# A change to a kernel

A Trainium2 kernel in raw Bass. Each change is traced through the code before it is run; then its result is given, and at the end why.

## The inputs

From the reference program:

~~~python
kernel_name = 'mk_xattn_ffn_d4_seqx_r8_0d60da'
~~~

The reference program's inputs, by name, type and shape:

~~~text
x: float32 [16, 56, 128]
ctx_1024: float32 [16, 1500, 128]
mask_BxS2_bf1: bool [16, 1500]
mask_BxS2_bk0: bool [16, 1500]
L0_xattn_Wq: float32 [128, 128]
L0_xattn_bq: float32 [128]
L0_xattn_Wk: float32 [128, 128]
L0_xattn_bk: float32 [128]
L0_xattn_Wv: float32 [128, 128]
L0_xattn_bv: float32 [128]
L0_xattn_Wo: float32 [128, 128]
L0_xattn_bo: float32 [128]
L0_ffn_W1: float32 [512, 128]
L0_ffn_b1: float32 [512]
L0_ffn_W2: float32 [128, 512]
L0_ffn_b2: float32 [128]
L1_xattn_ln_x_g: float32 [128]
L1_xattn_ln_x_b: float32 [128]
L1_xattn_ln_l_g: float32 [128]
L1_xattn_ln_l_b: float32 [128]
L1_xattn_q_gamma: float32 [64]
L1_xattn_k_gamma: float32 [64]
L1_xattn_W_q: float32 [128, 128]
L1_xattn_W_kv: float32 [128, 256]
L1_xattn_W_out: float32 [128, 128]
L1_xattn_b_out: float32 [128]
L1_ffn_Wg: float32 [128, 8]
L1_ffn_bg: float32 [8]
L1_ffn_W1: float32 [8, 128, 512]
L1_ffn_b1: float32 [8, 512]
L1_ffn_W2: float32 [8, 512, 128]
L1_ffn_b2: float32 [8, 128]
L2_xattn_ln1_s: float32 [128]
L2_xattn_ln1_b: float32 [128]
L2_xattn_lnc_s: float32 [128]
L2_xattn_lnc_b: float32 [128]
L2_xattn_Wq: float32 [128, 1024]
L2_xattn_Wkv: float32 [128, 2048]
L2_xattn_null_kv: float32 [2, 64]
L2_xattn_Wo: float32 [1024, 128]
L2_xattn_lno_s: float32 [128]
L2_xattn_lno_b: float32 [128]
L2_ffn_router_w: float32 [128, 8]
L2_ffn_router_b: float32 [8]
L2_ffn_w1: float32 [8, 128, 256]
L2_ffn_b1: float32 [8, 256]
L2_ffn_w2: float32 [8, 256, 128]
L2_ffn_b2: float32 [8, 128]
L3_xattn_Wq: float32 [128, 128]
L3_xattn_Wk: float32 [128, 128]
L3_xattn_Wv: float32 [128, 128]
L3_xattn_Wo: float32 [128, 128]
L3_xattn_bo: float32 [128]
L3_ffn_W_fc: float32 [512, 128]
L3_ffn_ln_w: float32 [512]
L3_ffn_ln_b: float32 [512]
L3_ffn_W_proj: float32 [128, 512]
~~~

## The kernel

This version passes the check below. Parts that the changes do not touch are left out, as marked.

~~~python
from collections import namedtuple
from contextlib import ExitStack
import concourse.bass as bass
from concourse import mybir
from concourse.alu_op_type import AluOpType as ALU
F32 = mybir.dt.float32
U8 = mybir.dt.uint8
BF16 = mybir.dt.bfloat16
ACT = mybir.ActivationFunctionType
AX = mybir.AxisListType
P = 128
B, Q, S2 = 16, 56, 1500
TOK = B * Q
TT = 2 * Q
NTT = TOK // TT
CH, NCH = 125, 12
HALF = 4 * TT
BANK = 512
FLT_MAX = 3.4028234663852886e38
# ... lines 20 to 35 left out
        sb = lambda name, shape, dt=F32: ctx.enter_context(nc.sbuf_tensor(name, shape, dt))
        self.nc = nc
        self.xT = sb("xT", [P, TOK])
        self.xnT = sb("xnT", [P, TOK])
        self.xn = sb("xn", [TT, NTT, P])
        self.stats = sb("stats", [TT, NTT, 6])
# ... lines 42 to 47 left out
        self.ctx_mv = sb("ctx_mv", [CH, B, NCH, 2])
        self.ident = self.const[:, C_ID:C_ID + P]
    def v(self, name, k=0, rows=P):
        c = Vectors.at[name] + k
        return self.vec[0:rows, c:c + 1]
def semaphores(ctx, nc, prefix, names):
    s = namedtuple("Semaphores", names)(*(nc.alloc_semaphore(name=prefix + n) for n in names.split()))
    ctx.callback(clear_semaphores, nc, list(s))
    return s
# ... lines 57 to 66 left out
LN_SEMS = "ln_tok ln_var ln_rstd ln_norm ln_feat ln_done"
# ... lines 68 to 89 left out
def ln_dve(dve, k, s, ps, link, eps, scale=None, bias=None, feature_major=True, meanwhile=None):
    nc = k.nc
    src = lambda t: ps[0:TT, t // 4, (t % 4) * P:(t % 4 + 1) * P]
# ... lines 93 to 133 left out
        self.last = [x for x in steps if x[1] not in {p[1] for p in prep}]
# ... lines 135 to 140 left out
    def before(self, kind, b, eng=None):
# ... lines 142 to 187 left out
KC = 12
LAST_CHUNK = S2 - P
LAST_TWICE = KC * P - S2
VW = 18
TWO_BF16_MINUS_ONES = -1.0058441162109375
RING = 4
class SmallHeadUnits:
# ... lines 195 to 198 left out
        self.units = list(self.prologue)
# ... lines 200 to 225 left out
    def filled(self, *what):
        return self.place[what] + 1
    def bank(self, *what):
        return 4 + self.place[what] % RING
    def emptied(self, *what):
        i = self.place[what]
        return self.units[i][3], self.count[i]
# ... lines 233 to 235 left out
def attention_16_small_heads(nc, k, name, src, scale, masked, weights=None):
    D, A = "D", "A"
    plan = SmallHeadUnits()
    NM = 1 if masked else 0
    NC = len(COMBOS)
    SROWS = 16 * NC + NM
    ROWS = SROWS + 2
# ... lines 243 to 245 left out
    with ExitStack() as ctx:
        sb = lambda n, shape, dt=F32: ctx.enter_context(nc.sbuf_tensor(name + n, shape, dt))
        PS = ctx.enter_context(nc.psum_tensor(name + "ps", [P, 8, BANK], F32))
# ... lines 249 to 252 left out
        ctx_loaded = (s.ctx_loaded0, s.ctx_loaded1, s.ctx_loaded2)
# ... lines 254 to 259 left out
        QS = sb("query_stack", [ROWS, 4, 4, TT], BF16)
        V = sb("values", [P, 2, KC * 8 * VW + 32 - VW])
        CT = sb("ctxT", [P, 3, S2])
        PT = sb("probsT", [P, 2, KC, 4, TT])
# ... lines 264 to 269 left out
        W = sb("w", [P, 6, P])
# ... lines 271 to 274 left out
        DUP = sb("not_twice", [P, 1])
# ... lines 276 to 278 left out
        if masked:
            MR = sb("mask", [P, 2, S2], U8)
# ... lines 281 to 283 left out
            BP = sb("bias_permuted", [P, 2])
# ... lines 285 to 299 left out
        def wait_emptied(eng, which):
            e, n = which
            eng.wait_ge(s.emptied_a if e == A else s.emptied_d, n)
# ... lines 303 to 313 left out
        def _(sp):
# ... lines 315 to 323 left out
            def stack(h):
                b, u = divmod(h, 2)
                slot = h % 4
                rows = slice(u, P, 2)
# ... lines 328 to 374 left out
        def _(pe):
# ... lines 376 to 391 left out
            def values(h, part):
# ... lines 393 to 542 left out
        def _(act):
            def empty(what, i, j, e):
                bank = plan.bank(what, i, j)
                act.wait_ge(s.filled, plan.filled(what, i, j))
                if what == "S":
                    h, tau = divmod(i, 4)
                    if h >= 2 and tau == 0 and j == 0:
                        act.wait_ge(s.pv_done, 4 * h - 4)
                    ins = nc.scalar.activation(PT[:, h % 2, 4 * j:4 * j + 4, tau, :],
                                               PS[:, bank, 0:HALF].rearrange("p (c n) -> p c n", c=4), ACT.Exp)
                elif what == "K":
                    if i >= 2:
                        act.wait_ge(s.parts_ready, NS * (i - 1))
                    to = KF[:, i % 2, j * 500:(j + 1) * 500]
                    if masked:
                        act.wait_ge(s.bias_ready, 1)
                        ins = nc.scalar.activation(to, PS[:, bank, 0:500], ACT.Identity, bias=BP[:, 1:2])
                    else:
                        ins = nc.scalar.copy(to, PS[:, bank, 0:500])
                elif what == "V":
                    if i >= 2:
                        act.wait_ge(s.pv_done, 8 * i - 8)
                    act.wait_ge(s.ones_ready, 4)
                    at = PS[:, bank, :].rearrange("p (c t n) -> p c t n", c=4, t=8)
                    to = columns(i % 2, slice(4 * j, 4 * j + 4))[:, :, :, 0:16]
                    if j < 2:
                        ins = nc.scalar.copy(to, at)
                    else:
                        act.wait_ge(s.dup_set, 3)
                        nc.scalar.copy(to[:, 0:3], at[:, 0:3])
                        ins = nc.scalar.mul(to[:, 3], at[:, 3], DUP[:])
                elif what == "M":
                    ins = nc.scalar.copy(QS[96:ROWS, i % 4].rearrange("p t n -> p (t n)"), PS[0:2 + NM, bank, 0:HALF])
                ins.then_inc(s.emptied_a, 1)
            def float_mask(b, thirds=range(3)):
                for j in thirds:
# ... lines 579 to 583 left out
                    nc.scalar.copy(MF[:, at], MR[:, b % 2, at]).then_inc(s.mask_float, 1)
            def key_high(b, thirds=range(3)):
                for j in thirds:
                    if masked:
                        act.wait_ge(s.keys_masked, b + 1)
                    else:
                        wait_emptied(act, plan.emptied("K", b, j))
# ... lines 591 to 594 left out
                    nc.scalar.copy(KP[:, b % 2, 0, at], KF[:, b % 2, at]).then_inc(s.hi_ready, 1)
            def copy_sums(h):
                act.wait_ge(s.pv_done, 4 * h + 4)
                if h >= 2:
                    wait_emptied(act, plan.emptied("R", h - 2, 0))
                nc.scalar.copy(OS[:, h % 2, :], PS[:, 3, h % 2 * TT:(h % 2 + 1) * TT]).then_inc(s.os_copied, 1)
            if masked:
                nc.scalar.copy(PI[:].rearrange("p (f t u) -> p f t u", u=2, t=4), halves_inner(k.ident)).then_inc(s.perm_ready, 1)
            act.wait_ge(s.w_loaded, 16)
# ... lines 604 to 606 left out
            nc.scalar.copy(WV[:].rearrange("p (t n) -> p t n", t=8),
                           W[:, 2:4, :].rearrange("p a (g n) -> p (a g) n", n=32)[:, :, 0:16]).then_inc(s.wv_ready, 1)
# ... lines 609 to 614 left out
            if masked:
                for h in range(2):
                    nc.scalar.activation(PS[:, h, 0:HALF], PS[:, h, 0:HALF], ACT.Identity, bias=BP[:, 0:1]).then_inc(s.biased, 1)
            act.wait_ge(s.scale_ready, 1)
            for h in range(2):
                if masked:
                    act.wait_ge(s.biased, h + 1)
                for j in range(2):
                    nc.scalar.mul(query_part(0, h)[:, :, j, :], projected(h), HS[:, j:j + 1]).then_inc(s.q0_ready, 1)
            act.wait_ge(s.parts_ready, 1)
            nc.scalar.copy(KP[:, 0, 1], KF[:, 0, :]).then_inc(s.parts_ready, 1)
            for h in range(2):
                act.wait_ge(s.rest_ready, 2 * h + 2)
                nc.scalar.copy(query_part(1, h), rest[:, h * B // 2:(h + 1) * B // 2]).then_inc(s.q1_ready, 1)
            nc.scalar.copy(IB[:], k.ident[0:TT, 0:TT]).then_inc(s.ident_ready, 1)
# ... lines 630 to 632 left out
            for h in range(2):
                for x in range(2):
                    nc.scalar.mul(WO[:, h, x, :], W[:, 4 + h, :], pair_mask[:, x:x + 1]).then_inc(s.out_w_ready, 1)
# ... lines 636 to 665 left out
        def _(dve):
            link = Chain(dve, s.dve_chain)
            def empty(what, i, j, e):
                bank = plan.bank(what, i, j)
                dve.wait_ge(s.filled, plan.filled(what, i, j))
                if what == "R":
                    link(nc.vector.reciprocal(PS[:, bank, 0:TT], PS[:, bank, 0:TT]))
                    nc.vector.tensor_tensor(Am[:, i % 2, :], OS[:, i % 2, :], PS[:, bank, 0:TT], ALU.mult
                                            ).then_inc(s.emptied_d, 1)
                elif what == "Y":
                    x = k.xT[:, i * Q:(i + 1) * Q]
                    nc.vector.scalar_tensor_tensor(x, PS[:, bank, 0:Q], bout[:], x, ALU.add, ALU.add
                                                   ).then_inc(s.emptied_d, 1)
# ... lines 679 to 695 left out
            if masked:
                dve.wait_ge(s.bias_pe, 1)
                nc.vector.tensor_copy(BP[:], PS[:, 3, 480:482]).then_inc(s.bias_ready, 1)
            nc.vector.tensor_scalar(HS[:], head_mask, scale, None, ALU.mult).then_inc(s.scale_ready, 1)
# ... lines 700 to 727 left out
class RingUnits:
    def __init__(self, units, first_bank, ring):
        self.units, self.first_bank, self.ring = units, first_bank, ring
# ... lines 731 to 736 left out
    def filled(self, *what):
        return self.place[what] + 1
    def bank(self, *what):
        return self.first_bank + self.place[what] % self.ring
    def emptied(self, *what):
        i = self.place[what]
        return self.units[i][3], self.count[i]
    def before(self, *what):
        i = self.place[what] - self.ring
        return (self.units[i][3], self.count[i]) if i >= 0 else None
def latent_units():
    keys = lambda b: [("K", b, j, "D") for j in range(3)]
    turned_keys = lambda b: [("T2", b, j, "ADA"[j]) for j in range(3)]
    units = keys(0) + turned_keys(0) + keys(1)
    for n in range(B):
        if n + 2 < B:
            units += keys(n + 2)
        if n:
# ... lines 755 to 761 stand in the diff
            units += [("Z", n - 1, 0, "D")]
    return RingUnits(units + [("O", B - 1, 0, "A"), ("Z", B - 1, 0, "D"), ("Y", 1, 0, "D")], 4, 4)
class LatentAhead:
    SEMS = "w_loaded ctx_loaded0 ctx_loaded1 ctx_loaded2 ctxt_loaded0 ctxt_loaded1 mask_loaded0 mask_loaded1"
    def __init__(self, ctx, nc, src):
        self.nc, self.src = nc, src
# ... lines 768 to 774 stand in the diff
        self.ctxt_loaded = (self.s.ctxt_loaded0, self.s.ctxt_loaded1)
# ... lines 776 to 782 stand in the diff
        sp.dma_start(self.MR[:, b % 2, :], self.src["mask_some"][b].partition_broadcast(TT)).then_inc(self.mask_loaded[b % 2], 16)
    def sync(self, sp):
        sp.dma_start(self.W[:], self.src["L1_attn_w"]).then_inc(self.s.w_loaded, 16)
        for b in range(2):
            self.load_raw(sp, b)
            self.load_turned(sp, b)
            self.load_mask(sp, b)
def latent_attention(nc, k, src, ahead):
    name, H, HD = "L1", 2, 64
    KEYS = S2 + Q
    KCOL = KEYS // 4
    REST = S2 - 3 * KCOL
    plan = latent_units()
# ... lines 796 to 804 stand in the diff
        GW = sb("w_scaled", [P, 2, P])
        WF = sb("w_centred", [P, P])
        GV = sb("w_values_scaled", [P, P])
        VT = sb("w_values_turned", [P, P])
        WVO = sb("w_values_out", [P, 2, H, P])
        CEN = sb("centring", [P, P])
        BB = sb("bias_spread", [P, CH])
        BK = sb("key_bias", [CH, P])
        BV = sb("value_bias", [P, 1])
# ... lines 814 to 820 stand in the diff
        MA = sb("maskadd", [TT, 2, KEYS])
        SM = sb("masked", [TT, KEYS])
        PR = sb("probs", [TT, KEYS])
        PT = sb("probsT", [CH, NCH + 1, TT])
        Qd = sb("queries", [P, B, H, Q])
        kT = sb("kT", [P, TOK])
# ... lines 827 to 834 stand in the diff
        ve = sb("ve", [CH, B, NCH])
        rs = sb("rs", [CH, B, NCH])
        ss = sb("ss", [CH, 24])
        rk = sb("rk", [CH, 24])
        ssum = sb("sums", [TT, 2])
# ... lines 840 to 845 stand in the diff
        def wait_emptied(eng, which):
            e, n = which
            eng.wait_ge(s.emptied_a if e == "A" else s.emptied_d, n)
        block = ctx.enter_context(nc.Block())
# ... lines 850 to 863 stand in the diff
                bank = plan.bank(what, b, j)
                if plan.before(what, b, j):
                    wait_emptied(pe, plan.before(what, b, j))
                if what == "K":
                    pe.wait_ge(ctxt_loaded[b % 2], 16 * (b // 2 + 1))
                    if b == 0 and j == 1:
                        pe.wait_ge(s.products_ready, 1)
# ... lines 871 to 873 left out
                elif what == "T2":
                    pe.wait_ge(s.k_normed, b + 1)
                    for i in range(4):
                        last = nc.tensor.transpose(PS[:, bank, i * CH:(i + 1) * CH], KN[:, 4 * j + i, :], k.ident[0:CH, 0:CH])
                elif what == "T3":
                    pe.wait_ge(s.exp_done, b + 1)
                    if j < 3:
                        for i in range(4):
                            c = 4 * j + i
                            last = nc.tensor.transpose(PS[0:CH, bank, i * TT:(i + 1) * TT], PR[:, c * CH:(c + 1) * CH],
                                                       k.ident[0:TT, 0:TT])
                    else:
                        last = nc.tensor.transpose(PS[0:Q, bank, 0:TT], PR[:, S2:KEYS], k.ident[0:TT, 0:TT])
# ... lines 887 to 895 stand in the diff
                    for x in range(2):
                        last = nc.tensor.transpose(PS[:, bank, x * TT:(x + 1) * TT], Z[:, x], k.ident[0:TT, 0:TT])
                elif what == "Y":
                    wait_emptied(pe, plan.emptied("Z", 8 * b + 7, 0))
                    for n in range(2 * H):
                        last = nc.tensor.matmul(PS[:, bank, 0:HALF], WVO[:, n // H, n % H, :],
                                                HT[:, n // H, n % H, b * HALF:(b + 1) * HALF], start=n == 0, stop=n == 2 * H - 1)
                last.then_inc(s.filled, 1)
            def scores(b, parts):
                if 0 in parts:
                    pe.wait_ge(s.max_done if b else s.lat_done, b if b else 1)
                    for j in range(1, 3):
                        wait_emptied(pe, plan.emptied("T2", b, j))
                q = Qd[:, b].rearrange("p h q -> p (h q)")
                for c in parts:
                    last = nc.tensor.matmul(PS[0:TT, c, 0:KCOL if c < 3 else REST], q,
                                            KT[:, c * KCOL:c * KCOL + (KCOL if c < 3 else REST)], start=True, stop=True)
                if 3 in parts:
                    last = nc.tensor.matmul(PS[0:TT, 3, REST:KCOL], q, kT[:, b * Q:(b + 1) * Q], start=True, stop=True)
                    last.then_inc(s.scores_filled, 1)
            ln_pe(pe, k, s, PS, feature_major=False)
            pe.wait_ge(s.fold_in, 1)
# ... lines 918 to 924 stand in the diff
            pe.wait_ge(s.turned_ready, 1)
            for x, values in enumerate((GV, VT)):
                for h in range(H):
# ... lines 928 to 933 stand in the diff
                    last = nc.tensor.matmul(PS[0:TT, 2 * w + t // 4, (t % 4) * P:(t % 4 + 1) * P],
                                            k.xnT[:, t * TT:(t + 1) * TT], W[:, w, :], start=True, stop=True)
                last.then_inc(s.qk_filled, 1)
            for j in range(3):
# ... lines 938 to 945 stand in the diff
            for w in range(2):
                for t in range(NTT):
                    last = nc.tensor.transpose(PS[:, 2 * w + t // 4, (t % 4) * TT:(t % 4 + 1) * TT],
                                               QK[:, w, t, :], k.ident[0:TT, 0:TT])
                last.then_inc(s.qk_turned, 1)
# ... lines 951 to 955 left out
            for n in range(B):
# ... lines 957 to 963 left out
                for j in range(4):
                    unit("T3", n, j)
# ... lines 966 to 968 left out
                if n:
                    unit("Z", n - 1, 0)
                if n + 1 < B:
                    scores(n + 1, range(4))
            unit("O", B - 1, 0)
            unit("Z", B - 1, 0)
            unit("Y", 1, 0)
        @block.gpsimd
# ... lines 977 to 983 stand in the diff
                nc.gpsimd.tensor_tensor(rs[:, b, :], ve[:, b, :], k.half_neg[0:CH, 0:NCH], ALU.pow).then_inc(s.rs_ready, 1)
            def key_norm(b):
                pool.wait_ge(s.ss_ready, b + 1)
                if b:
                    pool.wait_ge(s.k_normed, b)
                nc.gpsimd.tensor_tensor(rk[:], ss[:], k.half_neg[0:CH, 0:24], ALU.pow).then_inc(s.k_rms, 1)
                pool.wait_ge(s.k_rms, b + 1)
                if b:
                    pool.wait_ge(s.filled, plan.filled("T2", b - 1, 2))
                nc.gpsimd.tensor_tensor(by_head(KN[:]), by_head(K[:, b % 2]), rk[:].unsqueeze(2).to_broadcast([CH, 24, HD]),
# ... lines 994 to 996 left out
            pool.wait_ge(s.qk_ss, 1)
            nc.gpsimd.tensor_tensor(rq[:], ssq[:], k.half_neg[0:TT, 0:32], ALU.pow).then_inc(s.qk_rms, 1)
# ... lines 999 to 1008 left out
        def _(act):
            def empty(what, b, j):
                bank = plan.bank(what, b, j)
                act.wait_ge(s.filled, plan.filled(what, b, j))
                if what == "T2":
                    if b:
                        act.wait_ge(s.scores_filled, b)
                    ins = nc.scalar.copy(KT[:, 500 * j:500 * (j + 1)], PS[:, bank, 0:500])
# ... lines 1017 to 1038 stand in the diff
                    act.wait_ge(s.ss_ready, b)
                nc.scalar.activation(SQ[:], K[:, b % 2], ACT.Square).then_inc(s.squares, 1)
            def exp(n):
                act.wait_ge(s.max_done, n + 1)
                if n:
                    act.wait_ge(s.filled, plan.filled("T3", n - 1, 3))
                if n >= 2:
                    act.wait_ge(s.rinv_ready, n - 1)
                nc.scalar.activation(PR[:], SM[:], ACT.Exp, bias=nmax[:, n % 2:n % 2 + 1], scale=-1.0,
                                     accum_out=ssum[:, n % 2:n % 2 + 1]).then_inc(s.exp_done, 1)
            def mask(b):
                act.wait_ge(mask_loaded[b % 2], 16 * (b // 2 + 1))
                if b == 0:
                    act.wait_ge(s.constants, 1)
                if b >= 2:
                    act.wait_ge(s.max_done, b - 1)
                nc.scalar.activation(MA[:, b % 2, 0:S2], MR[:, b % 2, :], ACT.Identity, bias=BIG[0:TT], scale=-FLT_MAX
                                     ).then_inc(s.mask_ready, 1)
            act.wait_ge(s.qk_filled, 2)
            nc.scalar.copy(QK[:, 1].rearrange("p t n -> p (t n)"), PS[0:TT, 2:4, :].rearrange("p a n -> p (a n)")
                           ).then_inc(s.kk_copied, 1)
# ... lines 1060 to 1067 stand in the diff
                last = nc.scalar.copy(VL[:, 4 * n:4 * n + 4, :].rearrange("p a n -> p (a n)"), PS[0:Q, n, :])
            last.then_inc(s.vl_ready, 1)
            mask(0)
# ... lines 1071 to 1106 stand in the diff
                nc.vector.tensor_scalar(ve[:, b, :], k.ctx_mv[:, b, :, 1], 1e-5, None, ALU.add).then_inc(s.stats_ready, 1)
            def empty(what, b, j):
                bank = plan.bank(what, b, j)
# ... lines 1110 to 1120 stand in the diff
                        c = 4 * j + i
                        ins = nc.vector.scalar_tensor_tensor(K[:, b % 2, c, :], PS[0:CH, bank, i * P:(i + 1) * P],
                                                             rs[:, b, c:c + 1], BK[:], ALU.mult, ALU.add)
                elif what == "T2":
                    if b:
                        dve.wait_ge(s.scores_filled, b)
                    ins = nc.vector.tensor_copy(KT[:, 500 * j:500 * (j + 1)], PS[:, bank, 0:500])
                elif what == "T3":
# ... lines 1129 to 1135 stand in the diff
                    for x in range(2):
                        ins = nc.vector.tensor_copy(HT[:, x, :, b * Q:(b + 1) * Q],
# ... lines 1138 to 1144 stand in the diff
                if b:
                    dve.wait_ge(s.k_rms, b)
                link(nc.vector.tensor_reduce(ss[:], by_head(SQ[:]), AX.X, ALU.add))
                nc.vector.tensor_scalar(ss[:], ss[:], 1.0 / HD, 1e-16, ALU.mult, ALU.max).then_inc(s.ss_ready, 1)
            def maximum(b):
# ... lines 1150 to 1155 left out
            def meanwhile(n):
                if n == 0:
                    dve.wait_ge(ahead.s.w_loaded, 16)
                    nc.vector.tensor_scalar(GW[:], W[:, 1:3, :], k.v("L1_xg"), None, ALU.mult)
                    nc.vector.tensor_scalar(CEN[:], k.ident, -1.0 / P, None, ALU.add)
# ... lines 1161 to 1179 stand in the diff
            empty("K", 0, 0)
            empty("K", 0, 1)
            for w in range(2):
                dve.wait_ge(s.qk_squares, w + 1)
                last = nc.vector.tensor_reduce(ssq[:, 16 * w:16 * w + 16], qk_squares[w].rearrange("p (g d) -> p g d", d=HD),
                                               AX.X, ALU.add)
            link(last)
            nc.vector.tensor_scalar(ssq[:], ssq[:], 1.0 / HD, 1e-16, ALU.mult, ALU.max).then_inc(s.qk_ss, 1)
            empty("K", 0, 2)
            key_sums(0)
            stats(1)
            dve.wait_ge(s.qk_rms, 1)
            dve.wait_ge(s.kk_copied, 1)
            nc.vector.tensor_tensor(QK[:].rearrange("p w t (h d) -> p (w t h) d", h=2),
                                    QK[:].rearrange("p w t (h d) -> p (w t h) d", h=2),
                                    rq[:].unsqueeze(2).to_broadcast([TT, 32, HD]), ALU.mult).then_inc(s.qk_scaled, 1)
            dve.wait_ge(s.constants, 1)
            for half in range(2):
                dve.wait_ge(s.qk_turned, 1)
# ... lines 1199 to 1203 left out
            dve.wait_ge(s.qk_turned, 2)
            for half in range(2):
                last = nc.vector.tensor_copy(kT[:, half * HALF:(half + 1) * HALF], PS[:, 2 + half, 0:HALF])
            last.then_inc(s.lat_done, 1)
            empty("T2", 0, 1)
            maximum(0)
            for j in range(3):
                empty("K", 1, j)
            stats(2)
            key_sums(1)
            for n in range(B):
                if n:
                    maximum(n)
                if n + 2 < B:
                    for j in range(3):
# ... lines 1219 to 1224 stand in the diff
                    wait_emptied(dve, plan.emptied("O", n - 2, 0))
# ... lines 1226 to 1238 stand in the diff
NPR = 501
class WideAhead:
    SEMS = "w_loaded rows_loaded products scaled centred summed ve_ready spread"
    def __init__(self, ctx, nc, k, src):
        self.nc, self.k, self.src = nc, k, src
        self.s = semaphores(ctx, nc, "L2a", self.SEMS)
        sb = lambda n, shape, dt=F32: ctx.enter_context(nc.sbuf_tensor("L2" + n, shape, dt))
        H, HD = 16, 64
        self.QZ = sb("qz", [P, B, H * Q])
# ... lines 1248 to 1251 left out
        self.rs = sb("rs", [CH, B, NCH])
        self.W = self.WORK[0:HD].rearrange("p a b n -> p (a b) n").rearrange("p m (h n) -> p m h n", h=H)
        self.products = self.QZ[0:HD].rearrange("p b n -> p (b n)")[:, 0:2 * H * P].rearrange("p (m h n) -> p m h n", m=2, h=H)
    def sync(self, sp):
        s = self.s
        for n in (1, 2, 0, 3):
            sp.dma_start(self.W[:, n], self.src["L2_attn_w"][:, n]).then_inc(s.w_loaded, 16)
# ... lines 1259 to 1261 left out
    def gpsimd(self, pool):
        nc, s = self.nc, self.s
        pool.wait_ge(s.w_loaded, 64)
        pool.wait_ge(s.rows_loaded, 48)
        for n in (1, 2):
            for g in range(4):
# ... lines 1268 to 1270 left out
                nc.gpsimd.tensor_tensor(self.products[:, n - 1, heads], w, row(1), ALU.mult).then_inc(s.products, 1)
                pool.wait_ge(s.products, 4 * n + g - 3)
                nc.gpsimd.tensor_tensor(w, w, row(0), ALU.mult).then_inc(s.scaled, 1)
                pool.wait_ge(s.scaled, 4 * n + g - 3)
                nc.gpsimd.tensor_tensor(w[:, :, 0:P - 1], w[:, :, 0:P - 1], w[:, :, P - 1:P].to_broadcast([64, 4, P - 1]),
                                        ALU.subtract).then_inc(s.centred, 1)
        pool.wait_ge(s.ve_ready, 1)
        for b in range(B):
            nc.gpsimd.tensor_tensor(self.rs[:, b, :], self.rs[:, b, :], self.k.half_neg[0:CH, 0:NCH], ALU.pow).then_inc(s.spread, 1)
    def variances(self):
        self.nc.vector.tensor_scalar(self.rs[:], self.k.ctx_mv[:, :, :, 1], 1e-6, None, ALU.add).then_inc(self.s.ve_ready, 1)
    def vector(self, dve, link, n):
        nc, s = self.nc, self.s
        dve.wait_ge(s.products, 4 * n)
# ... lines 1285 to 1289 left out
class WideHeadUnits:
    def __init__(self):
        self.units = [("K", 0, j, "D") for j in range(3)]
# ... lines 1293 to 1309 left out
    def filled(self, *what):
        return self.place[what] + 1
    def bank(self, *what):
        return 6 + self.place[what] % 2
    def emptied(self, *what):
        i = self.place[what]
        return self.units[i][3], self.count[i]
# ... lines 1317 to 1319 left out
def attention_16_wide_heads(nc, k, src, ahead):
# ... lines 1321 to 1323 left out
    plan = WideHeadUnits()
    with ExitStack() as ctx:
        sb = lambda n, shape, dt=F32: ctx.enter_context(nc.sbuf_tensor(name + n, shape, dt))
        PS = ctx.enter_context(nc.psum_tensor(name + "ps", [P, 8, BANK], F32))
        s = semaphores(ctx, nc, name, LN_SEMS + " folded_q folded_q_ready folded_v folded_v_ready bias_filled bias_ready q_filled q_act q_dve "
# ... lines 1329 to 1331 left out
        s2 = semaphores(ctx, nc, name + "o", LN_SEMS)
        ctx_loaded = (s.ctx_loaded0, s.ctx_loaded1)
        mask_loaded = (s.mask_loaded0, s.mask_loaded1)
        QZ, WORK, W, U, rs = ahead.QZ, ahead.WORK, ahead.W, ahead.U, ahead.rs
        WQK = sb("wqk", [P, H, P])
        WVO = sb("wvo", [P, H, P])
        OB = sb("out_bias", [P, 1])
        BIG = sb("big", [P, 1])
        RAW = sb("raw", [CH, 2, NCH, P])
        V = sb("values", [CH + 1, 2, NCH, P])
        KT = sb("keys", [P, 2, S2 + 1])
        MR = sb("mask", [P, 2, S2], U8)
        MA = sb("maskadd", [P, 2, 3, NPR])
        PT = sb("probsT", [CH + 1, 2, NCH, P])
# ... lines 1346 to 1359 left out
        def wait_emptied(eng, which):
            e, n = which
            eng.wait_ge(s.emptied_a if e == A else s.emptied_d, n)
        def wait_context(eng, b):
            eng.wait_ge(ctx_loaded[b % 2], 16 * (b // 2 + 1))
# ... lines 1365 to 1368 left out
        def _(sp):
            def load_context(b):
                if b >= 2:
                    sp.wait_ge(s.v_ready, 3 * b - 3)
                sp.dma_start(RAW[:, b % 2], src["ctx"][b]).then_inc(ctx_loaded[b % 2], 16)
# ... lines 1374 to 1378 left out
            for u in range(2):
                sp.dma_start(V[CH:CH + 1, u, NCH - 1, :], k.ident[P - 1:P, :]).then_inc(s.null_rows, 16)
            def load_keys(b):
# ... lines 1382 to 1387 left out
                for rows in (slice(0, TT), slice(TT, P - 1)):
                    sp.dma_start(KT[rows, b % 2, 0:S2], src["ctxT"][b][rows]).then_inc(s.key_parts, 16)
# ... lines 1390 to 1531 left out
        def _(act):
            def empty(what, i, j, e):
                bank = plan.bank(what, i, j)
                act.wait_ge(s.filled, plan.filled(what, i, j))
                if what == "T":
                    if i >= 2:
                        act.wait_ge(s.filled, plan.filled("O", i - 2, 0))
                    ins = nc.scalar.copy(PT[:, i % 2, 4 * j:4 * j + 4, :].rearrange("p c n -> p (c n)"), PS[0:CH + 1, bank, :])
                elif what == "O":
                    ins = nc.scalar.copy(tile_rows(i), PS[:, bank, 0:P])
                ins.then_inc(s.emptied_a, 1)
# ... lines 1543 to 1550 left out
            def mask(b):
                wait_mask(act, b)
                if b >= 2:
                    act.wait_ge(s.max_done, RT * (b - 1))
                nc.scalar.activation(MA[:, b % 2, :, 0:500], MR[:, b % 2, :].rearrange("p (c n) -> p c n", c=3), ACT.Identity,
                                     bias=BIG[:], scale=-FLT_MAX).then_inc(s.mask_ready, 1)
# ... lines 1557 to 1585 left out
        def _(dve):
            link = Chain(dve, s.dve_chain)
            def empty(what, i, j, e):
                bank = plan.bank(what, i, j)
                dve.wait_ge(s.filled, plan.filled(what, i, j))
                if what == "T":
                    if i >= 2:
                        dve.wait_ge(s.filled, plan.filled("O", i - 2, 0))
                    ins = nc.vector.tensor_copy(PT[:, i % 2, 4 * j:4 * j + 4, :].rearrange("p c n -> p (c n)"), PS[0:CH + 1, bank, :])
                elif what == "K":
                    n = 500 if j < 2 else NPR
                    ins = nc.vector.tensor_copy(KT[:, i % 2, 500 * j:500 * j + n], PS[:, bank, 0:n])
                ins.then_inc(s.emptied_d, 1)
            def normalise(b, j):
                if j == 0:
                    wait_context(dve, b)
                    if b >= 2:
                        dve.wait_ge(s.filled, plan.filled("O", RT * (b - 1) - 1, 0))
                for c in range(4 * j, 4 * j + 4):
                    last = nc.vector.tensor_scalar(V[0:CH, b % 2, c, 0:P - 1], RAW[:, b % 2, c, 0:P - 1],
                                                   k.ctx_mv[:, b, c, 0:1], rs[:, b, c:c + 1], ALU.subtract, ALU.mult)
                last.then_inc(s.v_ready, 1)
# ... lines 1608 to 1616 left out
            def scale(m):
# ... lines 1618 to 1656 left out
class WeightsAhead:
    def __init__(self, ctx, nc, src, name, bias=None):
        self.nc, self.src, self.name, self.bias = nc, src, name, bias
        self.loaded, = semaphores(ctx, nc, name + "w", "loaded")
        self.W = ctx.enter_context(nc.sbuf_tensor(name + "w", [P, 2, 512], F32))
# ... lines 1662 to 1672 left out
def bitlinear_ffn(nc, k, src, weights, ahead=None):
    F, NF = 512, 4
    name = "L0f"
    with ExitStack() as ctx:
        sb = lambda n, shape, dt=F32: ctx.enter_context(nc.sbuf_tensor(name + n, shape, dt))
# ... lines 1678 to 1681 left out
        W, b1 = weights.W, weights.b
# ... lines 1683 to 1864 left out
def mixture_ffn(nc, k, src, name, NF, normalise, ahead=None):
    E = 8
    G = 72
    with ExitStack() as ctx:
        sb = lambda n, shape, dt=F32: ctx.enter_context(nc.sbuf_tensor(name + "f" + n, shape, dt))
# ... lines 1870 to 1873 left out
        w_loaded = (s.w_loaded0, s.w_loaded1)
# ... lines 1875 to 1896 left out
        bank = lambda h, c: (h * NF + c) % 4
# ... lines 1898 to 1932 left out
        def _(pe):
# ... lines 1934 to 1958 left out
            def out_bias():
# ... lines 1960 to 2001 left out
        def _(act):
            def up(e, h):
                for c in range(NF):
                    act.wait_ge(s.h_filled, 2 * NF * e + h * NF + c + 1)
                    nc.scalar.activation(hT[:, c, half(h)], ps[:, bank(h, c), 0:HALF], ACT.Relu,
                                         bias=k.v(name + "_b1", NF * e + c)).then_inc(s.h_act, 1)
# ... lines 2008 to 2033 left out
        def _(dve):
# ... lines 2035 to 2076 left out
            def out_bias():
# ... lines 2078 to 2114 left out
def ternary_ffn(nc, k, src, weights):
    F, NF = 512, 4
    name = "L3f"
    with ExitStack() as ctx:
        sb = lambda n, shape, dt=F32: ctx.enter_context(nc.sbuf_tensor(name + n, shape, dt))
# ... lines 2120 to 2122 left out
        W = weights.W
# ... lines 2124 to 2126 left out
        st = sb("st", [TT, NTT, 6])
# ... lines 2128 to 2178 left out
        def _(act):
# ... lines 2180 to 2187 left out
            for n in range(0, 2 * NF, 2):
                h, c = divmod(n, NF)
                act.wait_ge(s.turned, n + 1)
                nc.scalar.activation(hT[:, c, h * HALF:(h + 1) * HALF], ps[:, n % 2, 0:HALF], ACT.Identity,
                                     bias=k.v("L3_lnb", c), scale=k.v("L3_lnw", c)).then_inc(s.hT_act, 1)
        @block.vector
        def _(dve):
# ... lines 2195 to 2207 left out
            def statistics(h):
                for t in range(4 * h, 4 * h + 4):
                    dve.wait_ge(s.gelu_done, t + 1)
                    last = nc.vector.bn_stats(st[:, t, :], G[:, t, :])
                link(last)
                for t in range(4 * h, 4 * h + 4):
                    last = nc.vector.bn_aggr(mv[:, t, :], st[:, t, :])
                link(last)
                nc.vector.tensor_scalar(mv[:, 4 * h:4 * h + 4, 1], mv[:, 4 * h:4 * h + 4, 1], 1e-5, None,
                                        ALU.add).then_inc(s.var_ready, 1)
            def normalise(h):
                dve.wait_ge(s.rstd_ready, h + 1)
                for t in range(4 * h, 4 * h + 4):
                    last = nc.vector.tensor_scalar(G[:, t, :], G[:, t, :], mv[:, t, 0:1], rstd[:, t:t + 1],
                                                   ALU.subtract, ALU.mult)
                last.then_inc(s.norm_ready, 1)
# ... lines 2224 to 2262 left out
def build(nc, src, out, stages):
    with ExitStack() as ctx:
        k = Core(ctx, nc)
        load(nc, k, src)
        if "L0a" in stages:
            with ExitStack() as both:
                weights = WeightsAhead(both, nc, src, "L0_ffn", "L0_ffn_b1")
                attention_16_small_heads(nc, k, "L0", src, 8 ** -0.5, True, weights)
                if "L0f" in stages:
                    with ExitStack() as next_two:
                        ahead = LatentAhead(next_two, nc, src)
# ... lines 2274 to 2276 left out
        if "L1f" in stages:
            with ExitStack() as both:
                ahead = WideAhead(both, nc, k, src)
# ... lines 2280 to 2359 left out
def kernel(**inputs):
# ... lines 2361 to 2365 left out
    arrays, src = {}, {}
    for name, a in lay_out(inputs, _np).items():
        arrays["in_" + name] = a
        src[name] = nc.dram_tensor("in_" + name, a.shape, _mybir.dt.from_np(a.dtype), kind="ExternalInput").ap()
# ... lines 2370 to 2373 left out
~~~

## The check

Each version is built for the chip and then run in the instruction-level simulator with its race detector on. The run must end, and the outputs must be finite and agree with the reference within bounds. A version can fail by a data race, a semaphore race, a deadlock, NaN or inf, wrong values, a read of memory that it has not written, or a refusal by the build. The simulator fills memory that was never written with NaN and refuses most reads of bytes that still belong to an earlier tile. The race detector takes semaphore waits and drains, with what follows from them, as order. Queue order serves between TensorE's matmuls and transposes, except in the row-tile case below; on another engine it does not order a compute instruction's write after an earlier compute instruction's read, whatever the distance. It also counts as data races, when nothing orders them, two engines on one PSUM bank and 32-partition quadrant, reads included; two matmuls from different row tiles of one tiling mode into one bank and quadrant; and two Pool instructions in which different Q7 cores both read or both write the same 16 partitions, the cores being counted from each operand's start partition. A wait on an engine's compute instruction covers its earlier compute instructions. Most reads of SBUF or PSUM bytes last written under another tensor's name are refused, padding included.

## Change 1, to the kernel above

~~~diff
--- before.py
+++ after.py
@@ -755,7 +755,7 @@
             units += [("O", n - 1, 0, "A")]
         if n == B // 2 + 1:
             units += [("Y", 0, 0, "D")]
-        units += [("T3", n, j, "AAAD"[j]) for j in range(4)]
+        units += [("T3", n, j, "ADAD"[j]) for j in range(4)]
         if n + 1 < B:
             units += turned_keys(n + 1)
         if n:
@@ -768,7 +768,7 @@
         self.s = semaphores(ctx, nc, "L1a", self.SEMS)
         sb = lambda n, shape, dt=F32: ctx.enter_context(nc.sbuf_tensor("L1" + n, shape, dt))
         self.W = sb("w", [P, 4, P])
-        self.RAW = sb("raw", [CH, 3, NCH, P])
+        self.RAW = sb("raw", [CH, 6, NCH, P])
         self.CT = sb("rawT", [P, 2, S2])
         self.MR = sb("mask", [TT, 2, S2], U8)
         self.ctx_loaded = (self.s.ctx_loaded0, self.s.ctx_loaded1, self.s.ctx_loaded2)
@@ -776,7 +776,7 @@
         self.mask_loaded = (self.s.mask_loaded0, self.s.mask_loaded1)
     def load_raw(self, sp, b):
         for rows in (slice(0, TT), slice(TT, CH)):
-            sp.dma_start(self.RAW[rows, b % 3], self.src["ctx"][b][rows]).then_inc(self.ctx_loaded[b % 3], 16)
+            sp.dma_start(self.RAW[rows, b % 6], self.src["ctx"][b][rows]).then_inc(self.ctx_loaded[b % 3], 16)
     def load_turned(self, sp, b):
         sp.dma_start(self.CT[:, b % 2, :], self.src["ctxT"][b]).then_inc(self.ctxt_loaded[b % 2], 16)
     def load_mask(self, sp, b):
@@ -796,9 +796,9 @@
     with ExitStack() as ctx:
         sb = lambda n, shape, dt=F32: ctx.enter_context(nc.sbuf_tensor(name + n, shape, dt))
         PS = ctx.enter_context(nc.psum_tensor(name + "ps", [P, 8, BANK], F32))
-        s = semaphores(ctx, nc, name, LN_SEMS + " fold_in folded turned_ready products products_ready "
+        s = semaphores(ctx, nc, name, LN_SEMS + " fold_in folded turned_ready products products_ready bias_filled xm_ready bias_ready "
                        "constants stats_ready rs_ready filled emptied_a emptied_d squares ss_ready k_rms k_normed "
-                       "qk_filled qk_copied kk_copied qk_squares qk_ss qk_rms qk_scaled qk_turned lat_v vl_ready lat_done nm_ready v_ready "
+                       "qk_filled qk_copied kk_copied qk_squares qk_ss qk_rms qk_scaled qk_turned lat_v vl_ready lat_done "
                        "mask_ready scores_filled max_done exp_done rinv_ready dve_chain")
         ctx_loaded, ctxt_loaded, mask_loaded = ahead.ctx_loaded, ahead.ctxt_loaded, ahead.mask_loaded
         W, RAW, CT, MR = ahead.W, ahead.RAW, ahead.CT, ahead.MR
@@ -814,7 +814,6 @@
         BIG = sb("big", [P, 1])
         QG = sb("query_gain", [P, 1])
         K = sb("keys", [CH, 2, NCH, P])
-        V = sb("values", [CH, 3, NCH, P])
         SQ = sb("sq", [CH, NCH, P])
         KN = sb("kn", [CH, NCH, P])
         KT = sb("keysT", [P, S2])
@@ -827,8 +826,8 @@
         VL = sb("v_latents", [Q, B, P])
         QK = sb("qk", [TT, 2, NTT, P])
         Z = sb("z", [TT, 2, P])
+        OB = sb("out_bias", [P, 1])
         HT = sb("heads_out", [P, 2, H, TOK])
-        nm = sb("neg_mean", [CH, 2, NCH])
         ssq = sb("ssq", [TT, 32])
         rq = sb("rq", [TT, 32])
         st = sb("st", [CH, NCH, 6])
@@ -840,6 +839,7 @@
         nmax = sb("negmax", [TT, 2])
         rinv = sb("rinv", [TT, 2])
         qk_squares = (PT[0:TT].rearrange("p c n -> p (c n)")[:, 0:NTT * P], PR[:, 0:NTT * P])
+        XM = KT[:, 0:TOK]
         by_head = lambda ap: ap.rearrange("p c (h d) -> p (c h) d", h=H)
         banks = lambda ap: ap.rearrange("p (c n) -> p c n", c=4)
         chunk = lambda b, c: CT[:, b % 2, c * CH:(c + 1) * CH]
@@ -850,14 +850,16 @@
         @block.sync
         def _(sp):
             ahead.load_raw(sp, 2)
+            ahead.load_raw(sp, 3)
             for b in range(2, B):
                 sp.wait_ge(s.filled, plan.filled("K", b - 2, 2))
                 ahead.load_turned(sp, b)
                 sp.wait_ge(s.mask_ready, b - 1)
                 ahead.load_mask(sp, b)
-                if b + 1 < B:
-                    sp.wait_ge(s.v_ready, 3 * (b - 1))
-                    ahead.load_raw(sp, b + 1)
+                if b + 2 < B:
+                    if b >= 4:
+                        sp.wait_ge(s.filled, plan.filled("O", b - 4, 0))
+                    ahead.load_raw(sp, b + 2)
         @block.tensor
         def _(pe):
             def unit(what, b, j):
@@ -887,9 +889,10 @@
                 elif what == "O":
                     wait_emptied(pe, plan.emptied("T3", b, 2))
                     wait_emptied(pe, plan.emptied("T3", b, 3))
-                    pe.wait_ge(s.v_ready, 3 * b + 3)
+                    pe.wait_ge(ctx_loaded[b % 3], 32 * (b // 3 + 1))
+                    wait_emptied(pe, plan.emptied("T3", b, 1))
                     for c in range(NCH):
-                        nc.tensor.matmul(PS[0:TT, bank, 0:P], PT[:, c, :], V[:, b % 3, c, :], start=c == 0, stop=c == NCH - 1)
+                        nc.tensor.matmul(PS[0:TT, bank, 0:P], PT[:, c, :], RAW[:, b % 6, c, :], start=c == 0, stop=c == NCH - 1)
                     last = nc.tensor.matmul(PS[0:TT, bank, P:2 * P], PT[0:Q, NCH, :], VL[:, b, :], start=True, stop=True)
                 elif what == "Z":
                     wait_emptied(pe, plan.emptied("O", b, 0))
@@ -918,7 +921,7 @@
             nc.tensor.matmul(PS[:, 7, 0:P], CEN[:], GW[:, 0], start=True, stop=True)
             nc.tensor.matmul(PS[0:CH, 7, P:2 * P], BB[:], W[:, 1, :], start=True, stop=True)
             nc.tensor.matmul(PS[:, 5, 2 * P:2 * P + 1], W[:, 2, :], k.v("L1_xb"), start=True, stop=True)
-            nc.tensor.transpose(PS[:, 7, 2 * P:3 * P], GW[:, 1], k.ident)
+            nc.tensor.matmul(PS[:, 7, 2 * P:3 * P], GW[:, 1], CEN[:], start=True, stop=True)
             last = nc.tensor.transpose(PS[:, 7, 3 * P:4 * P], W[:, 2, :], k.ident)
             last.then_inc(s.folded, 1)
             ln_turn(pe, k, s, PS)
@@ -928,6 +931,7 @@
                     rows = slice(h * HD, (h + 1) * HD)
                     last = nc.tensor.matmul(PS[:, 5 + h, x * P:(x + 1) * P], values[rows], W[rows, 3, :], start=True, stop=True)
             last.then_inc(s.products, 1)
+            nc.tensor.matmul(PS[:, 5, 2 * P + 1:2 * P + 2], W[:, 3, :], BV[:], start=True, stop=True).then_inc(s.bias_filled, 1)
             pe.wait_ge(s.ln_done, 2)
             for w in range(2):
                 for t in range(NTT):
@@ -938,8 +942,9 @@
                 unit("K", 0, j)
             pe.wait_ge(s.qk_copied, 1)
             pe.wait_ge(s.kk_copied, 1)
+            pe.wait_ge(s.xm_ready, 1)
             for b in range(B):
-                last = nc.tensor.transpose(PS[0:Q, b // 4, (b % 4) * P:(b % 4 + 1) * P], k.xnT[:, b * Q:(b + 1) * Q], k.ident)
+                last = nc.tensor.transpose(PS[0:Q, b // 4, (b % 4) * P:(b % 4 + 1) * P], XM[:, b * Q:(b + 1) * Q], k.ident)
             last.then_inc(s.lat_v, 1)
             pe.wait_ge(s.vl_ready, 1)
             pe.wait_ge(s.qk_scaled, 1)
@@ -977,7 +982,6 @@
         def _(pool):
             nc.gpsimd.memset(BIG[:], FLT_MAX)
             nc.gpsimd.memset(MA[:, :, S2:KEYS], 0.0)
-            nc.gpsimd.memset(V[:, :, :, P - 1:P], 1.0)
             nc.gpsimd.memset(Qd[:], 0.0).then_inc(s.constants, 1)
             def deviations(b):
                 pool.wait_ge(s.stats_ready, b + 1)
@@ -1017,22 +1021,16 @@
                 elif what == "T3":
                     if b:
                         act.wait_ge(s.filled, plan.filled("O", b - 1, 0))
-                    ins = nc.scalar.copy(PT[:, 4 * j:4 * j + 4, :].rearrange("p c n -> p (c n)"), PS[0:CH, bank, 0:4 * TT])
+                    act.wait_ge(s.rs_ready, b + 1)
+                    for i in range(4):
+                        c = 4 * j + i
+                        ins = nc.scalar.mul(PT[:, c, :], PS[0:CH, bank, i * TT:(i + 1) * TT], rs[:, b, c:c + 1])
                 elif what == "O":
                     act.wait_ge(s.rinv_ready, b + 1)
                     if b:
                         act.wait_ge(s.filled, plan.filled("Z", b - 1, 0))
                     ins = nc.scalar.mul(Z[:].rearrange("p x n -> p (x n)"), PS[0:TT, bank, 0:2 * P], rinv[:, b % 2:b % 2 + 1])
                 ins.then_inc(s.emptied_a, 1)
-            def normalise(b, j):
-                if j == 0:
-                    act.wait_ge(s.nm_ready, b + 1)
-                    if b >= 3:
-                        act.wait_ge(s.filled, plan.filled("O", b - 3, 0))
-                for c in range(4 * j, 4 * j + 4):
-                    last = nc.scalar.activation(V[:, b % 3, c, 0:P - 1], RAW[:, b % 3, c, 0:P - 1], ACT.Identity,
-                                                bias=nm[:, b % 2, c:c + 1], scale=rs[:, b, c:c + 1])
-                last.then_inc(s.v_ready, 1)
             def squares(b):
                 wait_emptied(act, plan.emptied("K", b, 2))
                 if b:
@@ -1060,8 +1058,6 @@
             for w in range(2):
                 act.wait_ge(s.kk_copied if w else s.qk_copied, 1)
                 nc.scalar.activation(qk_squares[w], QK[:, w].rearrange("p t n -> p (t n)"), ACT.Square).then_inc(s.qk_squares, 1)
-            for j in range(3):
-                normalise(0, j)
             squares(0)
             act.wait_ge(s.lat_v, 1)
             for n in range(4):
@@ -1071,36 +1067,35 @@
             empty("T2", 0, 0)
             empty("T2", 0, 2)
             mask(1)
-            normalise(1, 0)
             exp(0)
-            normalise(1, 1)
-            normalise(1, 2)
             squares(1)
             for n in range(B):
                 if n:
                     exp(n)
+                if n + 2 < B:
+                    mask(n + 2)
+                if n:
                     empty("O", n - 1, 0)
-                if n + 2 < B:
-                    squares(n + 2)
                 empty("T3", n, 0)
-                empty("T3", n, 1)
                 empty("T3", n, 2)
                 if n + 1 < B:
                     empty("T2", n + 1, 0)
                     empty("T2", n + 1, 2)
                 if n + 2 < B:
-                    for j in range(3):
-                        normalise(n + 2, j)
-                    mask(n + 2)
+                    squares(n + 2)
             empty("O", B - 1, 0)
         @block.vector
         def _(dve):
             link = Chain(dve, s.dve_chain)
             def stats(b):
+                statistics(b, range(NCH))
+                aggregate(b)
+            def statistics(b, chunks):
                 dve.wait_ge(ctx_loaded[b % 3], 32 * (b // 3 + 1))
-                for c in range(NCH):
-                    last = nc.vector.bn_stats(st[:, c, :], RAW[:, b % 3, c, :])
+                for c in chunks:
+                    last = nc.vector.bn_stats(st[:, c, :], RAW[:, b % 6, c, :])
                 link(last)
+            def aggregate(b):
                 for c in range(NCH):
                     last = nc.vector.bn_aggr(k.ctx_mv[:, b, c, :], st[:, c, :])
                 link(last)
@@ -1110,11 +1105,6 @@
                 dve.wait_ge(s.filled, plan.filled(what, b, j))
                 if what == "K":
                     dve.wait_ge(s.rs_ready, b + 1)
-                    if j == 0:
-                        if b >= 2:
-                            dve.wait_ge(s.v_ready, 3 * b - 3)
-                        nc.vector.scalar_tensor_tensor(nm[:, b % 2, :], k.ctx_mv[:, b, :, 0], -1.0, rs[:, b, :], ALU.mult, ALU.mult
-                                                       ).then_inc(s.nm_ready, 1)
                     if b >= 2:
                         dve.wait_ge(s.k_normed, b - 1)
                     for i in range(4):
@@ -1129,7 +1119,9 @@
                     if b:
                         dve.wait_ge(s.filled, plan.filled("O", b - 1, 0))
                     if j < 3:
-                        ins = nc.vector.tensor_copy(PT[:, 4 * j:4 * j + 4, :].rearrange("p c n -> p (c n)"), PS[0:CH, bank, 0:4 * TT])
+                        ins = nc.vector.tensor_tensor(PT[:, 4 * j:4 * j + 4, :],
+                                                      PS[0:CH, bank, 0:4 * TT].rearrange("p (c n) -> p c n", c=4),
+                                                      rs[:, b, 4 * j:4 * j + 4].unsqueeze(2).to_broadcast([CH, 4, TT]), ALU.mult)
                     else:
                         ins = nc.vector.tensor_copy(PT[0:Q, NCH, :], PS[0:Q, bank, 0:TT])
                 elif what == "Z":
@@ -1138,7 +1130,7 @@
                                                     PS[:, bank, x * TT:(x + 1) * TT].rearrange("p (h q) -> p h q", h=H))
                 elif what == "Y":
                     x = k.xT[:, b * HALF:(b + 1) * HALF]
-                    ins = nc.vector.scalar_tensor_tensor(x, PS[:, bank, 0:HALF], k.v("L1_bout"), x, ALU.add, ALU.add)
+                    ins = nc.vector.scalar_tensor_tensor(x, PS[:, bank, 0:HALF], OB[:], x, ALU.add, ALU.add)
                 ins.then_inc(s.emptied_d, 1)
             def key_sums(b):
                 dve.wait_ge(s.squares, b + 1)
@@ -1161,19 +1153,21 @@
                     nc.vector.tensor_scalar(BB[:], k.ones[:, 0:CH], k.v("L1_xb"), None, ALU.mult).then_inc(s.fold_in, 1)
                 else:
                     dve.wait_ge(s.folded, 1)
-                    link(nc.vector.tensor_copy(BV[:], PS[:, 7, 3 * P - 1:3 * P]))
                     nc.vector.tensor_copy(WF[:], PS[:, 7, 0:P])
                     nc.vector.tensor_copy(BK[:], PS[0:CH, 7, P:2 * P])
-                    nc.vector.tensor_copy(VT[:], PS[:, 7, 3 * P:4 * P])
-                    nc.vector.tensor_copy(GV[:, P - 1:P], PS[:, 5, 2 * P:2 * P + 1])
-                    nc.vector.tensor_scalar(GV[:, 0:P - 1], PS[:, 7, 2 * P:3 * P - 1], BV[:], None, ALU.subtract).then_inc(s.turned_ready, 1)
+                    nc.vector.tensor_copy(BV[:], PS[:, 5, 2 * P:2 * P + 1])
+                    nc.vector.tensor_copy(GV[:], PS[:, 7, 2 * P:3 * P])
+                    nc.vector.tensor_copy(VT[:], PS[:, 7, 3 * P:4 * P]).then_inc(s.turned_ready, 1)
                     link(nc.vector.tensor_tensor(QG[:], k.v("L1_qg"), k.v("L1_kg"), ALU.mult))
             ln_dve(dve, k, s, PS, link, [1e-5, 1e-5], k.v("L1_lg"), k.v("L1_lb"), meanwhile=meanwhile)
             dve.wait_ge(s.ln_done, 2)
+            nc.vector.tensor_scalar(XM, k.xnT[:], k.v("L1_xb"), None, ALU.subtract).then_inc(s.xm_ready, 1)
             stats(0)
             dve.wait_ge(s.qk_filled, 1)
             nc.vector.tensor_copy(QK[:, 0].rearrange("p t n -> p (t n)"), PS[0:TT, 0:2, :].rearrange("p a n -> p (a n)")
                                   ).then_inc(s.qk_copied, 1)
+            dve.wait_ge(s.bias_filled, 1)
+            nc.vector.tensor_scalar(OB[:], PS[:, 5, 2 * P + 1:2 * P + 2], k.v("L1_bout"), None, ALU.add).then_inc(s.bias_ready, 1)
             dve.wait_ge(s.products, 1)
             nc.vector.tensor_copy(WVO[:].rearrange("p x h n -> p h x n"),
                                   PS[:, 5:7, 0:2 * P].rearrange("p h (x n) -> p h x n", x=2)).then_inc(s.products_ready, 1)
@@ -1219,6 +1213,9 @@
                         empty("K", n + 2, j)
                 if n == B // 2 + 1:
                     empty("Y", 0, 0)
+                if n and n + 4 < B:
+                    statistics(n + 4, range(4))
+                empty("T3", n, 1)
                 empty("T3", n, 3)
                 dve.wait_ge(s.exp_done, n + 1)
                 if n >= 2:
@@ -1226,13 +1223,16 @@
                 nc.vector.reciprocal(rinv[:, n % 2:n % 2 + 1], ssum[:, n % 2:n % 2 + 1]).then_inc(s.rinv_ready, 1)
                 if n + 1 < B:
                     empty("T2", n + 1, 1)
+                if n:
+                    empty("Z", n - 1, 0)
                 if n + 2 < B:
                     key_sums(n + 2)
-                if n:
-                    empty("Z", n - 1, 0)
-                for b in ([3, 4] if n == 0 else [n + 4]):
-                    if b < B:
-                        stats(b)
+                if n == 0:
+                    stats(3)
+                    stats(4)
+                elif n + 4 < B:
+                    statistics(n + 4, range(4, NCH))
+                    aggregate(n + 4)
             empty("Z", B - 1, 0)
             empty("Y", 1, 0)
 RT = 7
~~~

### Trace

1. The diff, in order.
   - `latent_units`: T3(n,1) moves from A to D.
   - `RAW` goes from 3 to 6 slots. `load_raw` writes slot `b % 6` but increments `ctx_loaded[b % 3]`.
   - Semaphores: `nm_ready v_ready` go; `bias_filled xm_ready bias_ready` come.
   - `V` and `nm` go; `OB` and the alias `XM = KT[:, 0:TOK]` come.
   - Sync: raw 3 is loaded at once, then raw b+2, with an O(b-4) wait from b=4.
   - PE: O reads RAW; bank 7 columns 256:384 become a matmul; a bias matmul goes to bank 5 column 257; latent transposes read XM.
   - Pool: the V memset goes.
   - ACT: T3 scales by `rs`; `normalise` goes; masks and squares move.
   - DVE: stats split; T3 multiplies by `rs`; Y uses OB; the folding lines change; Z and key_sums swap.

2. Space. RAW grows by 3·12·128·4 = 18432 bytes per partition, and V frees the same 18432. `nm` frees 96 bytes and OB takes one value, so the build has no new pressure.

3. T3 counts. DVE order in trip n is T3(n,1), T3(n,3), T2(n+1,1), Z(n-1). The plan lists T3, turned keys, then Z, so the D counts agree. ACT takes O(n-1), T3(n,0), T3(n,2), T2 0 and 2, which also matches. PE's O waits for T3 numbers 1, 2 and 3; number 2 on ACT covers number 0. PT is complete before it is read.

4. PT operands. ACT `mul` has a [CH,1] pointer from SBUF and a PSUM input. DVE's tensor_tensor has one PSUM and one broadcast SBUF input, so only one tensor comes from PSUM. ACT waits `rs_ready, b + 1`; DVE waited for the same count in empty("K", b, 0). Pool's `rs` is therefore ordered before both.

5. XM. DVE writes KT[:, 0:896] after `ln_done` 2 and increments `xm_ready`; PE waits for it. The first overwriter of KT is empty("T2", 0, ·), which waits for a `filled` value PE gives after the latent transposes. The bytes are written under KT's own name. This closes.

6. Bias in bank 5. DVE writes BV before the instruction incrementing `turned_ready`, so PE's `W[:, 3, :]`, BV matmul sees it. DVE waits `bias_filled` before reading column 257, and K(0,1), which reuses bank 5, waits `products_ready`, incremented afterwards. No bank conflict. Numerically, GV is the centred value weight, the latents have xb subtracted, and the probabilities sum to one, so xb's contribution returns through OB. The values agree.

7. RAW slot reuse. At b=4 raw 6 goes to slot 0, read by stats(0) and O(0). The wait for filled O(0) covers PE; O(0) depends on T3(0,3), emptied by DVE long after stats(0). At b=13 raw 15 goes to slot 3 after O(9). The data bytes of old slots are protected.

8. The semaphores of those loads. The removed wait was `sp.wait_ge(s.v_ready, 3 * (b - 1))` before raw b+1: raw 3 needed normalise(0), which needed `nm_ready`, hence stats(0), hence ctx_loaded0 ≥ 32 already waited. Raw 5 needed v_ready 9, hence stats(2). Question: does anything replace this, since raw n and raw n-3 still share `ctx_loaded[n % 3]`?

9. Raw 3. It is issued at block start with no wait. Raw 0 was issued in `ahead.sync` on ctx_loaded0. DVE's stats(0) waits ctx_loaded0 ≥ 32, while raw 0 and raw 3 together can supply 64. Whether the earlier stage waits for raw 0 is in left-out lines, so this instance is not decisive.

10. Raw 5, wholly within this block. Raw 2 is issued first, on ctx_loaded2, with two DMAs of 16. At b=3 SP waits for filled K(1,2) and mask_ready ≥ 2, then issues raw 5 on ctx_loaded2. The b=2 trip adds filled K(0,2) and mask_ready ≥ 1. Unit places: K0 0..2, T2 of 0 3..5, K1 6..8. K(1,2) at place 8 needs place 4, T2(0,1), emptied. DVE empties T2(0,1) before maximum(0), the three empty("K", 1, j) and only then stats(2). mask(1) on ACT has no wait on ctx_loaded2. So raw 5 can be in flight before the `dve.wait_ge(ctx_loaded[2], 32)` of stats(2), and nothing ordered raw 2's completion before it.

11. Does queue order save it? The Trainium skill's page on DMA: Bandwidth & Descriptors states that completion is not FIFO per issuing engine and that two DMAs in flight on one semaphore can meet a wait before the first has landed. Thus 32 may be composed of increments of raw 2 and raw 5. The data it guards, RAW slot 2, may not have landed.

12. Other trips. Raw 4 at b=2 waits for filled K(0,2) and mask_ready ≥ 1, while stats(1) comes after empty("K", 0, 2) on DVE: same fault against raw 1. Raw 6 at b=4 waits for O(0), which needs T3(0,3), but stats(3) comes at the end of trip 0: not ordered. From b=5 it closes: O(1) needs T3(1,3), after trip 0's stats(4), and raw 7 shares that semaphore. So the early trips are open and the steady state is sound.

13. Remaining moves. mask(n+2) waits max_done n+1, already met by exp(n). Its load needs at most O(n-3), so there is no cycle. squares(n+2) waits for K(n+2,2), emptied by DVE early in trip n; key_sums after Z(n-1) waits on it without a loop. `st` is linked between aggregate and the next statistics.

14. Weighing. Everything closes except the shared load counters in steps 9 to 12, where raw 2 against raw 5 is open on the printed lines. The expected report is a wait that different DMA increments can meet, possibly beside a data race on the same RAW bytes; the semaphore report should come first.

Verdict before the run: it fails with a semaphore race (chance of passing: 14 in 100).

### Result

The version failed with a semaphore race.

~~~text
SemaphoreRace: DVE (I-11569) waits for semaphore $103 L1actx_loaded0 >= 32, which can be met by SP (I-8849) (incremented it to 16), SP (I-8850) (incremented it to 32) and also by SP (I-9251) (incremented it to 48), SP (I-9252) (incremented it to 64): on hardware the wait may pass after either.
~~~

## Trying a fix

Step 9 found this and called it not decisive: raw 0 (I-8849, I-8850) and raw 3 (I-9251, I-9252) share ctx_loaded0, and neither stats(0)'s wait for 32 nor raw 0's completion precedes raw 3. Six slots need six counters, which also cures steps 10 and 12.

~~~diff
--- before.py
+++ after.py
@@ -763,5 +763,6 @@
     return RingUnits(units + [("O", B - 1, 0, "A"), ("Z", B - 1, 0, "D"), ("Y", 1, 0, "D")], 4, 4)
 class LatentAhead:
-    SEMS = "w_loaded ctx_loaded0 ctx_loaded1 ctx_loaded2 ctxt_loaded0 ctxt_loaded1 mask_loaded0 mask_loaded1"
+    SEMS = ("w_loaded ctx_loaded0 ctx_loaded1 ctx_loaded2 ctx_loaded3 ctx_loaded4 ctx_loaded5 "
+            "ctxt_loaded0 ctxt_loaded1 mask_loaded0 mask_loaded1")
     def __init__(self, ctx, nc, src):
         self.nc, self.src = nc, src
@@ -772,10 +773,11 @@
         self.CT = sb("rawT", [P, 2, S2])
         self.MR = sb("mask", [TT, 2, S2], U8)
-        self.ctx_loaded = (self.s.ctx_loaded0, self.s.ctx_loaded1, self.s.ctx_loaded2)
+        self.ctx_loaded = (self.s.ctx_loaded0, self.s.ctx_loaded1, self.s.ctx_loaded2,
+                           self.s.ctx_loaded3, self.s.ctx_loaded4, self.s.ctx_loaded5)
         self.ctxt_loaded = (self.s.ctxt_loaded0, self.s.ctxt_loaded1)
         self.mask_loaded = (self.s.mask_loaded0, self.s.mask_loaded1)
     def load_raw(self, sp, b):
         for rows in (slice(0, TT), slice(TT, CH)):
-            sp.dma_start(self.RAW[rows, b % 6], self.src["ctx"][b][rows]).then_inc(self.ctx_loaded[b % 3], 16)
+            sp.dma_start(self.RAW[rows, b % 6], self.src["ctx"][b][rows]).then_inc(self.ctx_loaded[b % 6], 16)
     def load_turned(self, sp, b):
         sp.dma_start(self.CT[:, b % 2, :], self.src["ctxT"][b]).then_inc(self.ctxt_loaded[b % 2], 16)
@@ -890,5 +892,5 @@
                     wait_emptied(pe, plan.emptied("T3", b, 2))
                     wait_emptied(pe, plan.emptied("T3", b, 3))
-                    pe.wait_ge(ctx_loaded[b % 3], 32 * (b // 3 + 1))
+                    pe.wait_ge(ctx_loaded[b % 6], 32 * (b // 6 + 1))
                     wait_emptied(pe, plan.emptied("T3", b, 1))
                     for c in range(NCH):
@@ -1092,5 +1094,5 @@
                 aggregate(b)
             def statistics(b, chunks):
-                dve.wait_ge(ctx_loaded[b % 3], 32 * (b // 3 + 1))
+                dve.wait_ge(ctx_loaded[b % 6], 32 * (b // 6 + 1))
                 for c in chunks:
                     last = nc.vector.bn_stats(st[:, c, :], RAW[:, b % 6, c, :])
~~~

Raw n+6 is the next load on raw n's counter, and SP issues it after filled O(n). PE waits on that counter before O(n), and DVE finishes stats of n before T3(n,3), which O(n) needs, so both waits precede the new increments. Three more semaphores are used, where nm_ready and v_ready went and three came. A left-out use of the old counters or a fault hidden behind this one is the remaining risk, judged small. Chance of passing: 84 in 100.

The patched version passed the check.

The run confirms that six counters, one per `RAW` slot, remove the reported race and that no further fault stops the check. It does not test the pairs of steps 10 and 12 one by one, and the patched version was not run on a chip. The patch cures the fault: it adds no wait and keeps the early loads and all six slots. Its price is three more semaphores. Six slots do not strictly need six counters: three would do if each load were ordered after the wait for the load three before it, or after that load's completion.

## Why change 1 failed

The deciding rule: an increment that a `wait_ge` did not count is safe when ordered after that wait, or after the increments that the wait counted. Before the change, the `v_ready` wait in front of the load gave that order. The Trainium skill's page on DMA: Bandwidth & Descriptors supports the rule. A chip could therefore read stale `RAW`. How often is not shown: no version was run on a chip.

The trace in hindsight. The verdict was right. Step 8 found the lost `v_ready` order, and steps 9 to 11 turned it into the fault. Step 9 held the reported pair open because of left-out lines; the message settles that nothing there orders it. Steps 10 and 12 rested the verdict on raw 2 against 5, 1 against 4 and 3 against 6. The message does not show these (not run one by one), but the printed order supports them, and separate counters remove all three in the patched version.

Step 2 goes too far with "no new pressure". `RAW` belongs to `LatentAhead`, which `build` creates for the stage before, while `V` was allocated inside `latent_attention`. That earlier stage therefore holds 18432 bytes more per partition; the build accepted it.

To carry over. When a DMA ring gets more slots or an earlier prefetch, check that its semaphores rotate with the slots, or that each load is still ordered after the wait for the load before it on its counter, or after that load's completion. For each removed wait, check whether it also gave one of these two orders.
